# PSUM bank plan of the Swin block reworked: probability transposes and the second LayerNorm's transposes share the score banks, with new TensorE waits and a reordered VectorE step

A Trainium2 kernel in raw Bass, reviewed for correctness before it was run.

## The reference

~~~python
import numpy as np
import jax
import jax.numpy as jnp
def _softmax(x, axis=-1):
    return jax.nn.softmax(x, axis=axis)
def _gelu(x):
    return jax.nn.gelu(x, approximate=True)
def _silu(x):
    return jax.nn.silu(x)
def _sigmoid(x):
    return jax.nn.sigmoid(x)
def _layernorm(x, axis=-1, eps=1e-5):
    m = jnp.mean(x, axis=axis, keepdims=True)
    v = jnp.var(x, axis=axis, keepdims=True)
    return (x - m) / jnp.sqrt(v + eps)
def _scatter_add(tgt, idx, src, axis=0):
    return tgt.at[idx].add(src)
def _segment_sum(src, seg, n):
    return jax.ops.segment_sum(src, seg, n)
kernel_name = 'mk_conv_seq_d1_conv_nhwc192_7ff0d2'
def setup_inputs(seed: int = 0):
    np.random.seed(seed)
    _w = jnp.asarray
    def _rec_inputs():
        import jax
        import jax.numpy as jnp
        _gk = jax.random.key(seed)
        x = -0.0004039 + 1 * jax.random.normal(jax.random.fold_in(_gk, 1), (16, 64, 64, 192), jnp.float32)
        return x
    x = _rec_inputs()
    def _L0_conv_setup():
        import jax, jax.numpy as jnp
        import numpy as np
        B, H, W, C = (16, 64, 64, 192)
        HEAD_DIM, N_HEADS, P = (32, 6, 8)
        SHIFT = P // 2
        EPS = 1e-05
        def _layernorm(x, g, b):
            mu = jnp.mean(x, -1, keepdims=True)
            var = jnp.mean((x - mu) ** 2, -1, keepdims=True)
            return (x - mu) * jax.lax.rsqrt(var + EPS) * g + b
        def _rel_bias(rel_pos):
            coords = np.stack(np.meshgrid(np.arange(P), np.arange(P), indexing='ij'), -1).reshape(-1, 2)
            rel = coords[:, None] - coords[None, :] + P - 1
            return rel_pos[:, rel[..., 0], rel[..., 1]]
        def _shift_mask():
            hw, ww = (H // P, W // P)
            m = np.zeros((hw, ww, P, P, P, P), dtype=bool)
            s = P - SHIFT
            m[-1, :, :s, :, s:, :] = True
            m[-1, :, s:, :, :s, :] = True
            m[:, -1, :, :s, :, s:] = True
            m[:, -1, :, s:, :, :s] = True
            return m.reshape(hw * ww, P * P, P * P)
        key = jax.random.key(seed)
        ks = jax.random.split(key, 8)
        f32 = jnp.float32
        rn = lambda k, shape: jax.random.normal(k, shape, f32) * 0.02
        return {'x': jax.random.normal(ks[0], (B, H, W, C), f32), 'g1': jnp.ones((C,), f32), 'b1': jnp.zeros((C,), f32), 'w_qkv': rn(ks[1], (C, 3 * C)), 'b_qkv': jnp.zeros((3 * C,), f32), 'rel_pos': rn(ks[2], (N_HEADS, 2 * P - 1, 2 * P - 1)), 'w_proj': rn(ks[3], (C, C)), 'b_proj': jnp.zeros((C,), f32), 'g2': jnp.ones((C,), f32), 'b2': jnp.zeros((C,), f32), 'w_mlp1': rn(ks[4], (C, 4 * C)), 'b_mlp1': jnp.zeros((4 * C,), f32), 'w_mlp2': rn(ks[5], (4 * C, C)), 'b_mlp2': jnp.zeros((C,), f32)}
    _L0_conv_all = _L0_conv_setup()
    _L0_conv_in = {k: v for k, v in _L0_conv_all.items() if k in ('g1', 'b1', 'w_qkv', 'b_qkv', 'rel_pos', 'w_proj', 'b_proj', 'g2', 'b2', 'w_mlp1', 'b_mlp1', 'w_mlp2', 'b_mlp2', )}
    del _L0_conv_all
    return {
        "x": x,
        "L0_conv_g1": _L0_conv_in["g1"],
        "L0_conv_b1": _L0_conv_in["b1"],
        "L0_conv_w_qkv": _L0_conv_in["w_qkv"],
        "L0_conv_b_qkv": _L0_conv_in["b_qkv"],
        "L0_conv_rel_pos": _L0_conv_in["rel_pos"],
        "L0_conv_w_proj": _L0_conv_in["w_proj"],
        "L0_conv_b_proj": _L0_conv_in["b_proj"],
        "L0_conv_g2": _L0_conv_in["g2"],
        "L0_conv_b2": _L0_conv_in["b2"],
        "L0_conv_w_mlp1": _L0_conv_in["w_mlp1"],
        "L0_conv_b_mlp1": _L0_conv_in["b_mlp1"],
        "L0_conv_w_mlp2": _L0_conv_in["w_mlp2"],
        "L0_conv_b_mlp2": _L0_conv_in["b_mlp2"],
    }
def reference(x, L0_conv_g1, L0_conv_b1, L0_conv_w_qkv, L0_conv_b_qkv, L0_conv_rel_pos, L0_conv_w_proj, L0_conv_b_proj, L0_conv_g2, L0_conv_b2, L0_conv_w_mlp1, L0_conv_b_mlp1, L0_conv_w_mlp2, L0_conv_b_mlp2):
    import jax
    import jax.numpy as jnp
    def _L0_conv_ref(x, g1, b1, w_qkv, b_qkv, rel_pos, w_proj, b_proj, g2, b2, w_mlp1, b_mlp1, w_mlp2, b_mlp2):
        import jax, jax.numpy as jnp
        import numpy as np
        B, H, W, C = (16, 64, 64, 192)
        HEAD_DIM, N_HEADS, P = (32, 6, 8)
        SHIFT = P // 2
        EPS = 1e-05
        def _layernorm(x, g, b):
            mu = jnp.mean(x, -1, keepdims=True)
            var = jnp.mean((x - mu) ** 2, -1, keepdims=True)
            return (x - mu) * jax.lax.rsqrt(var + EPS) * g + b
        def _rel_bias(rel_pos):
            coords = np.stack(np.meshgrid(np.arange(P), np.arange(P), indexing='ij'), -1).reshape(-1, 2)
            rel = coords[:, None] - coords[None, :] + P - 1
            return rel_pos[:, rel[..., 0], rel[..., 1]]
        def _shift_mask():
            hw, ww = (H // P, W // P)
            m = np.zeros((hw, ww, P, P, P, P), dtype=bool)
            s = P - SHIFT
            m[-1, :, :s, :, s:, :] = True
            m[-1, :, s:, :, :s, :] = True
            m[:, -1, :, :s, :, s:] = True
            m[:, -1, :, s:, :, :s] = True
            return m.reshape(hw * ww, P * P, P * P)
        hw, ww = (H // P, W // P)
        nw, pp = (hw * ww, P * P)
        h = _layernorm(x, g1, b1)
        h = jnp.roll(h, (-SHIFT, -SHIFT), axis=(1, 2))
        h = h.reshape(B, hw, P, ww, P, C).transpose(0, 1, 3, 2, 4, 5).reshape(B, nw, pp, C)
        qkv = (h @ w_qkv + b_qkv).reshape(B, nw, pp, 3, N_HEADS, HEAD_DIM)
        q, k, v = (qkv[..., 0, :, :], qkv[..., 1, :, :], qkv[..., 2, :, :])
        sim = jnp.einsum('bnphd,bnqhd->bhnpq', q, k) * HEAD_DIM ** (-0.5)
        sim = sim + _rel_bias(rel_pos)[None, :, None]
        mask = jnp.asarray(_shift_mask())[None, None]
        sim = jnp.where(mask, -jnp.inf, sim)
        probs = jax.nn.softmax(sim, axis=-1)
        attn = jnp.einsum('bhnpq,bnqhd->bnphd', probs, v).reshape(B, nw, pp, C)
        attn = attn @ w_proj + b_proj
        attn = attn.reshape(B, hw, ww, P, P, C).transpose(0, 1, 3, 2, 4, 5).reshape(B, H, W, C)
        attn = jnp.roll(attn, (SHIFT, SHIFT), axis=(1, 2))
        x = x + attn
        h = _layernorm(x, g2, b2)
        h = jax.nn.gelu(h @ w_mlp1 + b_mlp1, approximate=False)
        x = x + (h @ w_mlp2 + b_mlp2)
        return x
    def _gn(v, G=32, eps=1e-5):
        B_, H_, W_, C_ = v.shape
        g = v.reshape(B_, H_, W_, G, C_ // G)
        m = jnp.mean(g, axis=(1, 2, 4), keepdims=True)
        s = jnp.var(g, axis=(1, 2, 4), keepdims=True)
        return ((g - m) / jnp.sqrt(s + eps)).reshape(v.shape)
    def _ln_c(v, eps=1e-6):
        m = jnp.mean(v, axis=-1, keepdims=True)
        s = jnp.var(v, axis=-1, keepdims=True)
        return (v - m) / jnp.sqrt(s + eps)
    def _ln_t(v, eps=1e-5):
        m = jnp.mean(v, axis=-1, keepdims=True)
        s = jnp.var(v, axis=-1, keepdims=True)
        return (v - m) / jnp.sqrt(s + eps)
    def _to_tokens(v):
        B_, H_, W_, C_ = v.shape
        return v.reshape(B_, H_ * W_, C_)
    def _from_tokens(t, like):
        return t.reshape(like.shape)
    x = _L0_conv_ref(x, L0_conv_g1, L0_conv_b1, L0_conv_w_qkv, L0_conv_b_qkv, L0_conv_rel_pos, L0_conv_w_proj, L0_conv_b_proj, L0_conv_g2, L0_conv_b2, L0_conv_w_mlp1, L0_conv_b_mlp1, L0_conv_w_mlp2, L0_conv_b_mlp2)
    return x
_drawn_inputs = setup_inputs
def setup_inputs(seed=0):
    import zlib
    import numpy as np
    out = dict(_drawn_inputs(seed))
    spreads = {'L0_conv_g1': (1.0, 0.6),
     'L0_conv_b1': (0.0, 0.8),
     'L0_conv_b_qkv': (0.0, 0.3),
     'L0_conv_b_proj': (0.0, 0.1),
     'L0_conv_g2': (1.0, 0.6),
     'L0_conv_b2': (0.0, 0.8),
     'L0_conv_b_mlp1': (0.0, 0.1),
     'L0_conv_b_mlp2': (0.0, 0.1)}
    factors = {'L0_conv_w_qkv': 4.172, 'L0_conv_rel_pos': 8.0}
    for name, (base, spread) in spreads.items():
        noise = np.random.default_rng([zlib.crc32(name.encode()), seed]).standard_normal(out[name].shape)
        drawn = base * np.exp(spread * noise) if base else spread * noise
        out[name] = jnp.asarray(drawn.astype(out[name].dtype))
    for name, factor in factors.items():
        out[name] = (out[name] * factor).astype(out[name].dtype)
    return out
~~~

## The kernel before

This version passed the check below.

~~~python
from contextlib import ExitStack
import numpy as np
import concourse.bass as bass
from concourse import mybir
F32 = mybir.dt.float32
F32R = mybir.dt.float32r
ALU = mybir.AluOpType
ACT = mybir.ActivationFunctionType
AX_X = mybir.AxisListType.X
P = 128
B, H, W, C = 16, 64, 64, 192
HEADS, HD, WIN = 6, 32, 8
SHIFT = WIN // 2
WT = WIN * WIN
NWIN = W // WIN
T = WIN * W
NT = T // P
G = B * H // WIN
GPI = H // WIN
CB = C - P
HID = 4 * C
NH1 = HID // P
EPS = 1e-5
QSCALE = HD ** -0.5
MASKED = -1e30
HEAD_SETS = (slice(0, 4), slice(4, 6))
def swin_block(nc, x, wqkv, bqkv, ln, rel, mask, wproj, bproj, w1, b1, w2, b2, ident, out):
    with ExitStack() as ctx:
        def sb(name, shape, dt=F32):
            return ctx.enter_context(nc.sbuf_tensor(name, shape, dt))
        def sem(name):
            return ctx.enter_context(nc.semaphore(name))
        scores = ctx.enter_context(nc.psum_tensor("scores", [P, 4, 512], F32))
        ring = ctx.enter_context(nc.psum_tensor("ring", [P, 4, 512], F32))
        (PV0, PV1, TA1, TB1, PJ0, PJ1, QK0, QK1, QK2, V0, V1, V2, V3, Y0, Y1, Y2, TA2, TB2, Y3,
         H0, H1, H2, H3, PT0, PT1, PT2, H4, H5) = [ring[:, i % 4, :] for i in range(28)]
        qk_bank, v_bank, y_bank = (QK0, QK1, QK2), (V0, V1, V2, V3), (Y0, Y1, Y2, Y3)
        hid_bank, pt_bank, pj_bank = (H0, H1, H2, H3, H4, H5), (PT0, PT1, PT2), (PJ0, PJ1)
        eye = sb("eye", [P, P])
        raw_qkv = sb("raw_qkv", [P, 2, 3 * C])
        raw_w1 = sb("raw_w1", [P, 2, HID])
        lncol = sb("lncol", [P, 8])
        qkv_w = sb("qkv_w", [P, 2, 2, 3 * C], F32R)
        qkv_hi, qkv_lo = qkv_w[:, :, 0, :], qkv_w[:, :, 1, :]
        w1_hi = sb("w1_hi", [P, 2, HID], F32R)
        w1_lo = sb("w1_lo", [P, 2, HID], F32R)
        raw_w2 = sb("raw_w2", [P, NH1, C])
        w2_w = sb("w2_w", [P, NH1, 2, C], F32R)
        wp = sb("wp", [P, 2, C])
        bqkv_col = sb("bqkv_col", [P, 5])
        bias_qkv = sb("bias_qkv", [P, 5])
        b1_col = sb("b1_col", [P, NH1])
        bias_hid = sb("bias_hid", [P, NH1])
        bproj_all = sb("bproj_all", [P, C])
        b2_all = sb("b2_all", [P, C])
        rel_sb = sb("rel_sb", [P, HEADS, 4 * WT])
        mask_sb = sb("mask_sb", [P, 2, 4 * WT])
        bias_att = sb("bias_att", [P, 2, HEADS, 4 * WT])
        mhalf = sb("mhalf", [P, NT])
        xin = sb("xin", [P, NT, C])
        xres = sb("xres", [P, NT, C])
        stats = sb("stats", [P, 2, NT, 6])
        mv = sb("mv", [P, 2, NT, 2])
        veps = sb("veps", [P, 2, NT])
        rstd = sb("rstd", [P, 2, NT])
        xn = sb("xn", [P, 2, NT, 2 * P])
        hA_hi = sb("hA_hi", [P, T], F32R)
        hA_lo = sb("hA_lo", [P, T], F32R)
        hB = sb("hB", [P, T], F32R)
        mA_hi = sb("mA_hi", [P, T], F32R)
        mA_lo = sb("mA_lo", [P, T], F32R)
        mB = sb("mB", [P, T], F32R)
        qT = sb("qT", [P, 2, T])
        kT = sb("kT", [P, 2, T])
        vt = sb("vt", [P, NT, C])
        prob = sb("prob", [P, HEADS, 4 * WT])
        pmax = sb("pmax", [P, HEADS * 4])
        psum_ = sb("psum_", [P, HEADS * 4])
        prec = sb("prec", [P, HEADS * 4])
        pT = sb("pT", [P, HEADS, NT, P])
        attT = sb("attT", [P, 2, T])
        x2 = sb("x2", [P, NT, C])
        x2b = sb("x2b", [P, NT, C])
        hid = sb("hid", [P, NH1, T])
        hid_hi = sb("hid_hi", [P, NH1, T], F32R)
        hid_lo = sb("hid_lo", [P, NH1, T], F32R)
        yt = sb("yt", [P, NT, C])
        consts_in = sem("consts_in")
        prep_w = sem("prep_w")
        prep_mm = sem("prep_mm")
        prep_bias = sem("prep_bias")
        prep_att = sem("prep_att")
        prep_half = sem("prep_half")
        passed = sem("passed")
        x_in = sem("x_in")
        ln_stats = [sem("ln1_stats"), sem("ln2_stats")]
        ln_mv = [sem("ln1_mv"), sem("ln2_mv")]
        ln_eps = [sem("ln1_eps"), sem("ln2_eps")]
        ln_rstd = [sem("ln1_rstd"), sem("ln2_rstd")]
        ln_norm = [sem("ln1_norm"), sem("ln2_norm")]
        ln_dup = [sem("ln1_dup"), sem("ln2_dup")]
        xres_set = sem("xres_set")
        x2b_set = sem("x2b_set")
        turned = [sem("turned1"), sem("turned2")]
        hi_set = [sem("hi1_set"), sem("hi2_set")]
        lo_set = [sem("lo1_set"), sem("lo2_set")]
        qk_mm = sem("qk_mm")
        qk_set = sem("qk_set")
        v_mm = sem("v_mm")
        v_part = sem("v_part")
        v_set = sem("v_set")
        s_mm = sem("s_mm")
        s_biased = sem("s_biased")
        s_max = sem("s_max")
        s_less = sem("s_less")
        p_exp = sem("p_exp")
        p_sum = sem("p_sum")
        p_rec = sem("p_rec")
        p_norm = sem("p_norm")
        pt_mm = sem("pt_mm")
        pt_set = [sem("pt_set0"), sem("pt_set1")]
        pt_zero = sem("pt_zero")
        pv_mm = sem("pv_mm")
        att_set = [sem("attA_set"), sem("attB_set")]
        proj_mm = sem("proj_mm")
        x2_set = sem("x2_set")
        hid_mm = sem("hid_mm")
        hid_set = sem("hid_set")
        hid_split = [sem("hid_hi_set"), sem("hid_lo_set")]
        y_mm = sem("y_mm")
        y_part = sem("y_part")
        y_set = sem("y_set")
        y_out = sem("y_out")
        half_rows = SHIFT * W
        x_halves = x.rearrange("b (r i) w c -> (b r) (i w) c", i=SHIFT)
        out_halves = out.rearrange("b (r i) w c -> (b r) (i w) c", i=SHIFT)
        tiles_of_half = half_rows // P
        def half_at(g, half):
            at = (g >> 3) * (2 * GPI) + ((2 * (g & 7) + 1 + half) & (2 * GPI - 1))
            return at if isinstance(g, int) else nc.s_assert_within(at, 0, 2 * GPI * B - 1)
        def after(eng, s, value):
            if isinstance(value, int) and value <= 0:
                return
            eng.wait_ge(s, value)
        def wait_alone(eng, s, value):
            eng.wait_ge(s, value)
            if not isinstance(value, int):
                eng.sem_inc(passed, 1)
        def ww_cols(ap):
            rows = ap.rearrange("p (i c) -> p i c", c=W)
            regular = rows[:, :, SHIFT:W - SHIFT].rearrange("p i (w j) -> p w i j", j=WIN)
            ends = rows.rearrange("p i (h j) -> p i h j", j=SHIFT)
            wrapped = ends[:, :, 0:2 * NWIN:2 * NWIN - 1, :]
            return regular, wrapped
        def win_cols(ap):
            wins = ap.rearrange("p (w i j) -> p w i j", w=NWIN, j=WIN)
            regular = wins[:, 0:NWIN - 1]
            wrapped = wins[:, NWIN - 1].rearrange("p i (h j) -> p i h j", j=SHIFT)
            return regular, wrapped
        block = ctx.enter_context(nc.Block())
        @block.sync
        def _(sp):
            def load(g):
                after(sp, ln_norm[0], g)
                after(sp, xres_set, g)
                for half in range(2):
                    sp.dma_start(
                        xin[:, half * tiles_of_half:(half + 1) * tiles_of_half, :],
                        x_halves[half_at(g, half)].rearrange("(t p) c -> p t c", p=P),
                    ).then_inc(x_in, 16)
            def store(g):
                for half in range(2):
                    at = half_at(g, half)
                    wait_alone(sp, y_set, NT * g + 2 * (half + 1))
                    sp.dma_start(
                        out_halves[at].rearrange("(t p) c -> p t c", p=P),
                        yt[:, half * tiles_of_half:(half + 1) * tiles_of_half, :],
                    ).then_inc(y_out, 16)
            load(0)
            for dst, src in (
                (lncol[:], ln), (raw_qkv[:], wqkv), (bqkv_col[:], bqkv), (eye[:], ident),
                (rel_sb[:], rel), (mask_sb[:], mask), (wp[:], wproj),
                (bproj_all[:], bproj.partition_broadcast(P)), (raw_w1[:], w1), (b1_col[:], b1),
                (raw_w2[:], w2), (b2_all[:], b2.partition_broadcast(P)),
            ):
                sp.dma_start(dst, src).then_inc(consts_in, 16)
            load(1)
            load(2)
            with sp.Fori(1, G - 2) as g:
                load(g + 2)
                store(g - 1)
            store(G - 3)
            store(G - 2)
            store(G - 1)
            sp.wait_ge(y_out, 32 * G)
        @block.tensor
        def _(pe):
            def mm(dst, lhs, rhs, first=True, last=True):
                return pe.matmul(dst, lhs, rhs, start=first, stop=last)
            def prep():
                pe.wait_ge(consts_in, 12 * 16)
                col = 0
                for m, (a, n, at) in enumerate(((0, P, 0), (P, P, 0), (2 * P, CB, 0), (2 * P + CB, CB, CB),
                                                (2 * C, P, 0), (2 * C + P, CB, 0))):
                    col = m if m < 3 else m - 1
                    dst = TA1[at:at + n, col:col + 1]
                    mm(dst, raw_qkv[:, 0, a:a + n], lncol[:, 2:3], True, False)
                    mm(dst, raw_qkv[0:CB, 1, a:a + n], lncol[0:CB, 3:4], False, True)
                for m in range(NH1):
                    dst = TB1[:, m:m + 1]
                    mm(dst, raw_w1[:, 0, m * P:(m + 1) * P], lncol[:, 6:7], True, False)
                    last = mm(dst, raw_w1[0:CB, 1, m * P:(m + 1) * P], lncol[0:CB, 7:8], False, True)
                last.then_inc(prep_mm, 1)
            def turn(g, n, bank_a, bank_b):
                pe.wait_ge(ln_dup[n], g + 1)
                for part, bank in ((0, bank_a), (1, bank_b)):
                    for t in range(NT):
                        last = pe.transpose(bank[:, t * P:(t + 1) * P],
                                            xn[:, n, t, part * P:(part + 1) * P], eye[:])
                    last.then_inc(turned[n], 1)
            def product(dst, w_hi, w_lo, m, a_hi, a_lo, b):
                cols = slice(m * P, (m + 1) * P)
                mm(dst, w_hi[:, 0, cols], a_hi, True, False)
                mm(dst, w_lo[:, 0, cols], a_hi, False, False)
                mm(dst, w_hi[:, 0, cols], a_lo, False, False)
                mm(dst, w_hi[:, 1, cols], b, False, False)
                return mm(dst, w_lo[:, 1, cols], b, False, True)
            def turn1(g):
                after(pe, hid_set, NH1 * (g - 1))
                turn(g, 0, TA1, TB1)
            def v_tile(t):
                cols, at = slice(2 * C, 3 * C), slice(t * P, (t + 1) * P)
                both = v_bank[t][:, 0:2 * C]
                mm(both, hA_hi[:, at], qkv_w[:, 0, :, cols], True, False)
                mm(both, hB[:, at], qkv_w[:, 1, :, cols], False, False)
                return mm(both[:, 0:C], hA_lo[:, at], qkv_hi[:, 0, cols], False, True)
            def score_part(heads, tt, w):
                for tp in range(2):
                    for h in heads:
                        ww = 4 * tt + 2 * tp + w
                        r = h % 4
                        rows = slice(HD * r, HD * (r + 1))
                        at = (h // 4) * 4 * WT + (2 * tt + w) * WT
                        last = mm(scores[WT * tp:WT * (tp + 1), r, at:at + WT],
                                  qT[rows, h // 4, ww * WT:(ww + 1) * WT],
                                  kT[rows, h // 4, ww * WT:(ww + 1) * WT])
                return last
            def front(g):
                pe.wait_ge(hi_set[0], 2 * g + 2)
                pe.wait_ge(lo_set[0], 2 * g + 2)
                for m in range(3):
                    if m == 2:
                        after(pe, x2_set, 2 * g - 1)
                    product(qk_bank[m], qkv_hi, qkv_lo, m, hA_hi[:], hA_lo[:], hB[:]).then_inc(qk_mm, 1)
                pe.wait_ge(qk_set, 3 * g + 2)
                after(pe, s_biased, 2 * g)
                for t in range(NT):
                    last = score_part((0, 1, 2, 3), t // 2, t % 2)
                    if t == NT - 1:
                        last.then_inc(s_mm, 1)
                        pe.wait_ge(qk_set, 3 * g + 3)
                    if t == 0:
                        after(pe, x2_set, 2 * g)
                    v_tile(t).then_inc(v_mm, 1)
            def front_end(g):
                pe.wait_ge(s_biased, 2 * g + 1)
                for t in range(NT):
                    last = score_part((4, 5), t // 2, t % 2)
                last.then_inc(s_mm, 1)
            def turn_probs(g):
                for n in range(3):
                    after(pe, hid_set, NH1 * (g - 1) + 1 + n)
                    pe.wait_ge(p_norm, 2 * g + 1 + n // 2)
                    for v in range(2):
                        for tt in range(2):
                            last = pe.transpose(
                                pt_bank[n][:, (2 * v + tt) * P:(2 * v + tt + 1) * P],
                                prob[:, 2 * n + v, tt * 2 * WT:(tt + 1) * 2 * WT], eye[:])
                    last.then_inc(pt_mm, 1)
            def back(g):
                for heads, n in ((range(4), 2), (range(4, HEADS), 3)):
                    pe.wait_ge(pt_set[0], 3 * g + n)
                    wait_alone(pe, pt_set[1], 3 * g + n)
                    if n == 2:
                        pe.wait_ge(v_set, NT * g + NT)
                    for t in range(NT):
                        for h in heads:
                            last = mm((PV0, PV1)[h // 4][HD * (h % 4):HD * (h % 4 + 1), t * P:(t + 1) * P],
                                      vt[:, t, h * HD:(h + 1) * HD], pT[:, h, t, :])
                last.then_inc(pv_mm, 1)
            def project(g):
                for n in range(2):
                    for u in range(2):
                        t = slice((2 * n + u) * P, (2 * n + u + 1) * P)
                        dst = pj_bank[n][:, u * C:(u + 1) * C]
                        pe.wait_ge(att_set[0], g + 1)
                        mm(dst, attT[:, 0, t], wp[:, 0, :], True, False)
                        pe.wait_ge(att_set[1], g + 1)
                        last = mm(dst, attT[0:CB, 1, t], wp[0:CB, 1, :], False, True)
                    last.then_inc(proj_mm, 1)
            def y_tile(g, t, scores_of=None):
                at = slice(t * P, (t + 1) * P)
                both = y_bank[t][:, 0:2 * C]
                pe.wait_ge(hid_split[0], NH1 * g + NH1)
                for m in range(NH1):
                    mm(both, hid_hi[:, m, at], w2_w[:, m, :, :], m == 0, False)
                if scores_of is not None:
                    front_end(scores_of)
                pe.wait_ge(hid_split[1], NH1 * g + NH1)
                for m in range(NH1):
                    last = mm(both[:, 0:C], hid_lo[:, m, at], w2_w[:, m, 0, :], False, m == NH1 - 1)
                last.then_inc(y_mm, 1)
            def mlp2(g, front_ran):
                if front_ran:
                    for t in range(NT - 1):
                        pe.wait_ge(v_set, NT * g + 2 * NT + t + 1)
                        y_tile(g, t, g + 2 if t == 0 else None)
                    pe.wait_ge(v_set, NT * g + 3 * NT)
                else:
                    pe.wait_ge(x2_set, 2 * g + 4)
                    for t in range(NT - 1):
                        y_tile(g, t)
                pe.wait_ge(y_set, NT * g + 1)
                turn(g + 1, 1, TA2, TB2)
                pe.wait_ge(y_set, NT * g + 2)
                y_tile(g, NT - 1)
            def mlp1(g, woven):
                after(pe, y_set, NT * g - 1)
                pe.wait_ge(hi_set[1], 2 * g + 1)
                cols = slice(0, P)
                mm(H0, w1_hi[:, 0, cols], mA_hi[:], True, False)
                mm(H0, w1_lo[:, 0, cols], mA_hi[:], False, False)
                pe.wait_ge(hi_set[1], 2 * g + 2)
                pe.wait_ge(lo_set[1], 2 * g + 1)
                mm(H0, w1_hi[:, 0, cols], mA_lo[:], False, False)
                pe.wait_ge(lo_set[1], 2 * g + 2)
                mm(H0, w1_hi[:, 1, cols], mB[:], False, False)
                mm(H0, w1_lo[:, 1, cols], mB[:], False, True).then_inc(hid_mm, 1)
                for m in range(1, NH1):
                    if m == 3:
                        after(pe, y_set, NT * g)
                    if m == 4:
                        if woven:
                            turn_probs(g + 1)
                        pe.wait_ge(hid_set, NH1 * g + 4)
                    if m == 5 and woven:
                        pe.wait_ge(pt_set[0], 3 * g + 4)
                        wait_alone(pe, pt_set[1], 3 * g + 4)
                    product(hid_bank[m], w1_hi, w1_lo, m, mA_hi[:], mA_lo[:], mB[:]).then_inc(hid_mm, 1)
            prep()
            pe.wait_ge(prep_bias, 1)
            pe.wait_ge(prep_w, 1)
            turn1(0)
            front(0)
            front_end(0)
            turn_probs(0)
            back(0)
            turn1(1)
            project(0)
            front(1)
            front_end(1)
            pe.wait_ge(v_set, 2 * NT)
            turn(0, 1, TA2, TB2)
            mlp1(0, True)
            with pe.Fori(1, G - 1) as g:
                back(g)
                turn1(g + 1)
                project(g)
                front(g + 1)
                mlp2(g - 1, True)
                mlp1(g, True)
            back(G - 1)
            project(G - 1)
            mlp2(G - 2, False)
            mlp1(G - 1, False)
            for t in range(NT):
                if t == NT - 1:
                    pe.wait_ge(y_set, NT * (G - 1) + 2)
                y_tile(G - 1, t)
        @block.scalar
        def _(act):
            def copy_probs(g):
                for n in range(3):
                    act.wait_ge(pt_mm, 3 * g + 1 + n)
                    act.copy(pT[0:WT, 2 * n:2 * n + 2, :, 0:WT].rearrange("p h t q -> p (h t) q"),
                             pt_bank[n][0:WT, :].rearrange("p (x q) -> p x q", q=WT)).then_inc(pt_set[0], 1)
            def back(g):
                act.wait_ge(pv_mm, g + 1)
                for dst, src in zip(ww_cols(attT[0:CB, 1, :]), win_cols(PV1[0:CB, :])):
                    last = act.activation(dst, src, ACT.Identity, bias=bias_qkv[0:CB, 4:5])
                last.then_inc(att_set[1], 1)
            def front(g):
                for n, (bank, dst) in enumerate(((TA1, hA_hi), (TB1, hB))):
                    act.wait_ge(turned[0], 2 * g + 1 + n)
                    src_r, src_w = ww_cols(bank)
                    dst_r, dst_w = win_cols(dst[:])
                    act.copy(dst_r, src_r)
                    act.copy(dst_w, src_w).then_inc(hi_set[0], 1)
                for m in range(3):
                    act.wait_ge(qk_mm, 3 * g + 1 + m)
                    if m < 2:
                        act.activation((qT, kT)[m][:, 0, :], qk_bank[m], ACT.Identity,
                                       bias=bias_qkv[:, m:m + 1]).then_inc(qk_set, 1)
                    else:
                        act.activation(qT[0:CB, 1, :], qk_bank[m][0:CB, :], ACT.Identity,
                                       bias=bias_qkv[0:CB, m:m + 1])
                        act.activation(kT[0:CB, 1, :], qk_bank[m][CB:P, :], ACT.Identity,
                                       bias=bias_qkv[CB:P, m:m + 1]).then_inc(qk_set, 1)
                for t in range(NT):
                    act.wait_ge(v_mm, NT * g + 1 + t)
                    act.copy(vt[:, t, :], v_bank[t][:, 0:C]).then_inc(v_part, 1)
            def exps(g):
                for n, hs in enumerate(HEAD_SETS):
                    act.wait_ge(s_less, 2 * g + 1 + n)
                    act.activation(prob[:, hs], prob[:, hs], ACT.Exp).then_inc(p_exp, 1)
            def mlp1(g, woven):
                for n, (bank, dst) in enumerate(((TA2, mA_hi), (TB2, mB))):
                    act.wait_ge(turned[1], 2 * g + 1 + n)
                    act.copy(dst[:], bank).then_inc(hi_set[1], 1)
                after(act, y_mm, NT * g)
                def high(m):
                    act.wait_ge(hid_set, NH1 * g + m + 1)
                    act.copy(hid_hi[:, m, :], hid[:, m, :]).then_inc(hid_split[0], 1)
                for m in range(NH1):
                    if m == 4 and woven:
                        copy_probs(g + 1)
                    act.wait_ge(hid_mm, NH1 * g + 1 + m)
                    act.activation(hid[:, m, :], hid_bank[m], ACT.Gelu,
                                   bias=bias_hid[:, m:m + 1]).then_inc(hid_set, 1)
                    if m > 0:
                        high(m - 1)
                high(NH1 - 1)
            act.wait_ge(prep_bias, 1)
            act.wait_ge(pt_zero, 1)
            front(0)
            exps(0)
            copy_probs(0)
            back(0)
            front(1)
            exps(1)
            mlp1(0, True)
            with act.Fori(1, G - 1) as g:
                back(g)
                front(g + 1)
                exps(g + 1)
                mlp1(g, True)
            back(G - 1)
            mlp1(G - 1, False)
        @block.vector
        def _(dve):
            def prep():
                dve.memset(mhalf[:], -0.5).then_inc(prep_half, 1)
                dve.memset(pT[:].bitcast(mybir.dt.uint32), 0).then_inc(pt_zero, 1)
                dve.wait_ge(pt_zero, 1)
                dve.wait_ge(consts_in, 12 * 16)
                for n in range(2):
                    for a, b, s in ((0, P, QSCALE), (P, 2 * P, 1.0), (2 * P, 2 * P + CB, QSCALE),
                                    (2 * P + CB, 3 * C, 1.0)):
                        dve.tensor_scalar(qkv_hi[:, n, a:b], raw_qkv[:, n, a:b], lncol[:, n:n + 1], s,
                                          ALU.mult, ALU.mult)
                    dve.tensor_scalar(w1_hi[:, n, :], raw_w1[:, n, :], lncol[:, 4 + n:5 + n], None, ALU.mult)
                dve.tensor_copy(w2_w[:, :, 0, :], raw_w2[:])
                dve.wait_ge(prep_mm, 1)
                for n in range(2):
                    for a, b, s in ((0, P, QSCALE), (P, 2 * P, 1.0), (2 * P, 2 * P + CB, QSCALE),
                                    (2 * P + CB, 3 * C, 1.0)):
                        dve.tensor_scalar(raw_qkv[:, n, a:b], raw_qkv[:, n, a:b], lncol[:, n:n + 1], s,
                                          ALU.mult, ALU.mult)
                    last = dve.tensor_scalar(raw_w1[:, n, :], raw_w1[:, n, :], lncol[:, 4 + n:5 + n], None,
                                             ALU.mult)
                last.then_inc(prep_w, 1)
                dve.wait_ge(prep_w, 1)
                dve.tensor_tensor(qkv_lo[:], raw_qkv[:], qkv_hi[:], ALU.subtract)
                dve.tensor_tensor(w1_lo[:], raw_w1[:], w1_hi[:], ALU.subtract)
                dve.tensor_tensor(w2_w[:, :, 1, :], raw_w2[:], w2_w[:, :, 0, :], ALU.subtract)
                dve.tensor_tensor(bias_qkv[:, 0:4], TA1[:, 0:4], bqkv_col[:, 0:4], ALU.add)
                dve.tensor_tensor(bias_qkv[0:CB, 4:5], TA1[0:CB, 4:5], bqkv_col[0:CB, 4:5], ALU.add)
                dve.tensor_tensor(bias_hid[:], TB1[:, 0:NH1], b1_col[:], ALU.add).then_inc(prep_w, 1)
                dve.wait_ge(prep_w, 2)
                dve.tensor_scalar(bias_qkv[:, 0:1], bias_qkv[:, 0:1], QSCALE, None, ALU.mult)
                dve.tensor_scalar(bias_qkv[0:CB, 2:3], bias_qkv[0:CB, 2:3], QSCALE, None,
                                  ALU.mult).then_inc(prep_bias, 1)
                for kind in range(2):
                    for h in range(HEADS):
                        last = dve.tensor_tensor(bias_att[:, kind, h, :], rel_sb[:, h, :],
                                                 mask_sb[:, kind, :], ALU.add)
                last.then_inc(prep_att, 1)
            def moments(g, n, src):
                for t in range(NT):
                    last = dve.bn_stats(stats[:, n, t, :], src[:, t, :])
                last.then_inc(ln_stats[n], 1)
                wait_alone(dve, ln_stats[n], g + 1)
                for t in range(NT):
                    last = dve.bn_aggr(mv[:, n, t, :], stats[:, n, t, :])
                last.then_inc(ln_mv[n], 1)
            def normalise(g, n, src):
                after(dve, turned[n], 2 * g)
                dve.wait_ge(ln_rstd[n], g + 1)
                for t in range(NT):
                    last = dve.tensor_scalar(xn[:, n, t, 0:C], src[:, t, :], mv[:, n, t, 0:1],
                                             rstd[:, n, t:t + 1], ALU.subtract, ALU.mult)
                last.then_inc(ln_norm[n], 1)
                dve.wait_ge(ln_norm[n], g + 1)
                dve.tensor_copy(xn[:, n, :, C:2 * P], xn[:, n, :, P:C]).then_inc(ln_dup[n], 1)
            def moments1(g):
                dve.wait_ge(x_in, 32 * g + 32)
                moments(g, 0, xin)
            def copy_probs(g):
                for n in range(3):
                    dve.wait_ge(pt_mm, 3 * g + 1 + n)
                    dve.tensor_copy(pT[WT:P, 2 * n:2 * n + 2, :, WT:P].rearrange("p h t q -> p (h t) q"),
                                    pt_bank[n][WT:P, :].rearrange("p (x q) -> p x q", q=WT)).then_inc(pt_set[1], 1)
            def back(g):
                dve.wait_ge(pv_mm, g + 1)
                for dst, src in zip(ww_cols(attT[:, 0, :]), win_cols(PV0)):
                    last = dve.tensor_scalar(dst, src, bias_qkv[:, 3:4], None, ALU.add)
                last.then_inc(att_set[0], 1)
            def residual(g):
                after(dve, x2b_set, g)
                dve.wait_ge(xres_set, g + 1)
                for n in range(2):
                    dve.wait_ge(proj_mm, 2 * g + 1 + n)
                    dve.tensor_tensor(x2[:, 2 * n:2 * n + 2, :], xres[:, 2 * n:2 * n + 2, :],
                                      pj_bank[n][:, 0:2 * C].rearrange("p (t c) -> p t c", c=C),
                                      ALU.add).then_inc(x2_set, 1)
                dve.wait_ge(x2_set, 2 * g + 2)
                moments(g, 1, x2)
            def low1(g):
                dve.wait_ge(hi_set[0], 2 * g + 1)
                for (d, s, h) in zip(win_cols(hA_lo[:]), ww_cols(TA1), win_cols(hA_hi[:])):
                    last = dve.tensor_tensor(d, s, h, ALU.subtract)
                last.then_inc(lo_set[0], 1)
                dve.wait_ge(hi_set[0], 2 * g + 2)
                for (d, s, h) in zip(win_cols(hB[CB:P, :]), ww_cols(TB1[CB:P, :]), win_cols(hB[CB:P, :])):
                    last = dve.tensor_tensor(d, s, h, ALU.subtract)
                last.then_inc(lo_set[0], 1)
            def values(g, t):
                dve.wait_ge(v_part, NT * g + 1 + t)
                dve.tensor_tensor(vt[:, t, :], vt[:, t, :], v_bank[t][:, C:2 * C], ALU.add).then_inc(v_set, 1)
            def prob_rows(n):
                hs = HEAD_SETS[n]
                rows = slice(hs.start * 4, hs.stop * 4)
                p3 = prob[:, hs, :].rearrange("p h (w k) -> p (h w) k", k=WT)
                return rows, p3
            def biased(g, n):
                last_row = ((g & 7) + 1) >> 3
                src = (scores[:, 0:4, 0:4 * WT], scores[:, 0:2, 4 * WT:8 * WT])[n]
                dve.wait_ge(s_mm, 2 * g + 1 + n)
                dve.tensor_tensor(prob[:, HEAD_SETS[n], :], src, bias_att[:, last_row, HEAD_SETS[n], :],
                                  ALU.add).then_inc(s_biased, 1)
            def less_max(g, n):
                rows, p3 = prob_rows(n)
                dve.wait_ge(s_biased, 2 * g + 1 + n)
                dve.tensor_reduce(pmax[:, rows], p3, AX_X, ALU.max).then_inc(s_max, 1)
                dve.wait_ge(s_max, 2 * g + 1 + n)
                dve.tensor_tensor(p3, p3, pmax[:, rows].unsqueeze(2).broadcast_to([P, rows.stop - rows.start, WT]),
                                  ALU.subtract).then_inc(s_less, 1)
            def sums(g, n):
                rows, p3 = prob_rows(n)
                dve.wait_ge(p_exp, 2 * g + 1 + n)
                dve.tensor_reduce(psum_[:, rows], p3, AX_X, ALU.add).then_inc(p_sum, 1)
                dve.wait_ge(p_sum, 2 * g + 1 + n)
                dve.reciprocal(prec[:, rows], psum_[:, rows]).then_inc(p_rec, 1)
            def mlp_lo(g):
                dve.wait_ge(hi_set[1], 2 * g + 1)
                dve.tensor_tensor(mA_lo[:], TA2, mA_hi[:], ALU.subtract).then_inc(lo_set[1], 1)
                dve.wait_ge(hi_set[1], 2 * g + 2)
                dve.tensor_tensor(mB[CB:P, :], TB2[CB:P, :], mB[CB:P, :], ALU.subtract).then_inc(lo_set[1], 1)
            def result(g, t):
                if t == 0:
                    dve.wait_ge(x2b_set, g + 1)
                    after(dve, y_out, 32 * g)
                dve.wait_ge(y_mm, NT * g + 1 + t)
                dve.tensor_tensor(yt[:, t, :], x2b[:, t, :], y_bank[t][:, 0:C], ALU.add).then_inc(y_part, 1)
                dve.wait_ge(y_part, NT * g + 1 + t)
                dve.tensor_tensor(yt[:, t, :], yt[:, t, :], y_bank[t][:, C:2 * C], ALU.add).then_inc(y_set, 1)
            def steps(g, first=False, last=False, x_after=True):
                back(g)
                if not last:
                    low1(g + 1)
                residual(g)
                if last:
                    normalise(g, 1, x2)
                else:
                    values(g + 1, 0)
                    normalise(g, 1, x2)
                    values(g + 1, 1)
                    biased(g + 1, 0)
                    values(g + 1, 2)
                    values(g + 1, 3)
                    less_max(g + 1, 0)
                    biased(g + 1, 1)
                    less_max(g + 1, 1)
                if not first:
                    result(g - 1, 0)
                    result(g - 1, 1)
                if not last:
                    sums(g + 1, 0)
                if not first:
                    result(g - 1, 2)
                mlp_lo(g)
                if not first:
                    result(g - 1, 3)
                if not last:
                    sums(g + 1, 1)
                if x_after and not last:
                    moments1(g + 2)
                if not last:
                    copy_probs(g + 1)
                if x_after and not last:
                    normalise(g + 2, 0, xin)
            prep()
            moments1(0)
            normalise(0, 0, xin)
            low1(0)
            for t in range(NT):
                values(0, t)
            dve.wait_ge(prep_att, 1)
            for n in range(2):
                biased(0, n)
                less_max(0, n)
            moments1(1)
            sums(0, 0)
            sums(0, 1)
            normalise(1, 0, xin)
            copy_probs(0)
            steps(0, first=True)
            with dve.Fori(1, G - 2) as g:
                steps(g)
            steps(G - 2, x_after=False)
            steps(G - 1, last=True)
            for t in range(NT):
                result(G - 1, t)
        @block.gpsimd
        def _(pool):
            def scale(g, n):
                wait_alone(pool, ln_mv[n], g + 1)
                pool.tensor_scalar(veps[:, n, :], mv[:, n, :, 1], EPS, None, ALU.add).then_inc(ln_eps[n], 1)
                pool.wait_ge(ln_eps[n], g + 1)
                pool.tensor_tensor(rstd[:, n, :], veps[:, n, :], mhalf[:], ALU.pow).then_inc(ln_rstd[n], 1)
            def keep_x(g):
                pool.wait_ge(x_in, 32 * g + 32)
                after(pool, x2_set, 2 * g)
                pool.tensor_tensor(xres[:], xin[:], bproj_all[:].unsqueeze(1).broadcast_to([P, NT, C]),
                                   ALU.add).then_inc(xres_set, 1)
            def keep_x2(g):
                after(pool, y_set, NT * g)
                pool.tensor_tensor(x2b[:], x2[:], b2_all[:].unsqueeze(1).broadcast_to([P, NT, C]),
                                   ALU.add).then_inc(x2b_set, 1)
            def probs(g):
                for n, hs in enumerate(HEAD_SETS):
                    rows = slice(hs.start * 4, hs.stop * 4)
                    p3 = prob[:, hs, :].rearrange("p h (w k) -> p (h w) k", k=WT)
                    pool.wait_ge(p_rec, 2 * g + 1 + n)
                    pool.tensor_tensor(p3, p3, prec[:, rows].unsqueeze(2).broadcast_to([P, rows.stop - rows.start, WT]),
                                       ALU.mult).then_inc(p_norm, 1)
            def low(g):
                for m in range(NH1):
                    pool.wait_ge(hid_split[0], NH1 * g + m + 1)
                    pool.tensor_tensor(hid_lo[:, m, :], hid[:, m, :], hid_hi[:, m, :],
                                       ALU.subtract).then_inc(hid_split[1], 1)
            pool.wait_ge(prep_half, 1)
            scale(0, 0)
            pool.wait_ge(consts_in, 12 * 16)
            keep_x(0)
            scale(1, 0)
            probs(0)
            with pool.Fori(0, G - 2) as g:
                scale(g, 1)
                keep_x(g + 1)
                probs(g + 1)
                scale(g + 2, 0)
                keep_x2(g)
                low(g)
            scale(G - 2, 1)
            keep_x(G - 1)
            probs(G - 1)
            keep_x2(G - 2)
            low(G - 2)
            scale(G - 1, 1)
            keep_x2(G - 1)
            low(G - 1)
def _token(win_kind):
    i, j = np.meshgrid(np.arange(WIN), np.arange(WIN), indexing="ij")
    if win_kind == "wrapped":
        j = (j + SHIFT) % WIN
    return i.ravel(), j.ravel()
def _places():
    iq = np.zeros((P, 4 * WT), np.int64)
    jq, ik, jk, wrap = iq.copy(), iq.copy(), iq.copy(), np.zeros((P, 4 * WT), bool)
    for tp in range(2):
        for tt in range(2):
            for w in range(2):
                last = 4 * tt + 2 * tp + w == NWIN - 1
                i, j = _token("wrapped" if last else "regular")
                rows, cols = slice(WT * tp, WT * (tp + 1)), slice((2 * tt + w) * WT, (2 * tt + w + 1) * WT)
                iq[rows, cols], jq[rows, cols] = i[:, None], j[:, None]
                ik[rows, cols], jk[rows, cols] = i[None, :], j[None, :]
                wrap[rows, cols] = last
    return iq, jq, ik, jk, wrap
def _lay_out(inputs):
    a = {k: np.asarray(v) for k, v in inputs.items()}
    f = np.float32
    p = "L0_conv_"
    def two_parts(w):
        return np.ascontiguousarray(np.stack([w[:P], np.concatenate([w[P:], w[P:]])], 1))
    def two_cols(v):
        return np.stack([v[:P], np.concatenate([v[P:], v[P:]])], 1)
    order = np.concatenate([np.arange(0, P), np.arange(C, C + P), np.arange(P, C), np.arange(C + P, 2 * C),
                            np.arange(2 * C, 3 * C)])
    bq = a[p + "b_qkv"][order]
    zeros = np.zeros(CB, f)
    bqkv = np.stack([bq[0:P], bq[P:2 * P], bq[2 * P:3 * P], bq[2 * C:2 * C + P],
                     np.concatenate([bq[2 * C + P:], zeros])], 1)
    ln = np.concatenate([two_cols(a[p + n]) for n in ("g1", "b1", "g2", "b2")], 1)
    iq, jq, ik, jk, wrap = _places()
    rel = a[p + "rel_pos"][:, iq - ik + WIN - 1, jq - jk + WIN - 1].transpose(1, 0, 2)
    across_cols = wrap & ((jq < SHIFT) != (jk < SHIFT))
    across_rows = (iq < SHIFT) != (ik < SHIFT)
    mask = np.stack([across_cols, across_cols | across_rows], 1).astype(f) * f(MASKED)
    c = np.ascontiguousarray
    return {
        "x": c(a["x"]), "wqkv": two_parts(a[p + "w_qkv"][:, order]), "bqkv": c(bqkv), "ln": c(ln),
        "rel": c(rel), "mask": c(mask), "wproj": two_parts(a[p + "w_proj"]), "bproj": c(a[p + "b_proj"]),
        "w1": two_parts(a[p + "w_mlp1"]), "b1": c(a[p + "b_mlp1"].reshape(NH1, P).T),
        "w2": c(a[p + "w_mlp2"].reshape(NH1, P, C).transpose(1, 0, 2)), "b2": c(a[p + "b_mlp2"]),
        "ident": np.eye(P, dtype=f),
    }
def kernel(**inputs):
    import concourse.bacc as bacc
    from concourse.bass_utils import run_bass_kernel_spmd
    arrays = _lay_out(inputs)
    nc = bacc.Bacc("TRN2", target_bir_lowering=False, num_devices=1)
    args = {k: nc.dram_tensor(f"in_{k}", v.shape, F32, kind="ExternalInput").ap() for k, v in arrays.items()}
    out = nc.dram_tensor("out", (B, H, W, C), F32, kind="ExternalOutput").ap()
    swin_block(nc, out=out, **args)
    r = run_bass_kernel_spmd(nc, [{f"in_{k}": v for k, v in arrays.items()}], core_ids=[0])
    return r.results[0]["out"]
~~~

## The change

The score banks stand idle for much of each trip, so `PT0`, `PT1`, `TA2` and `TB2` move into them and the four-bank ring rotates over 24 uses instead of 28. `Y0` to `Y3` then occupy four different banks, and the MLP output tiles no longer wait for one another. The TensorE waits are rewritten to match the new predecessor of each bank. `pv_mm` counts each half of the value product so that VectorE can start on `PV0` early, and `mlp_lo` moves ahead of three of the four `result` calls.

~~~diff
--- before.py
+++ after.py
@@ -31,10 +31,11 @@
         def sem(name):
             return ctx.enter_context(nc.semaphore(name))
         scores = ctx.enter_context(nc.psum_tensor("scores", [P, 4, 512], F32))
         ring = ctx.enter_context(nc.psum_tensor("ring", [P, 4, 512], F32))
-        (PV0, PV1, TA1, TB1, PJ0, PJ1, QK0, QK1, QK2, V0, V1, V2, V3, Y0, Y1, Y2, TA2, TB2, Y3,
-         H0, H1, H2, H3, PT0, PT1, PT2, H4, H5) = [ring[:, i % 4, :] for i in range(28)]
+        PT0, PT1, TA2, TB2 = [scores[:, i, :] for i in range(4)]
+        (PV0, PV1, TA1, TB1, PJ0, PJ1, QK0, QK1, QK2, V0, V1, V2, V3, Y0, Y1, Y2, Y3,
+         H0, H1, H2, H3, PT2, H4, H5) = [ring[:, i % 4, :] for i in range(24)]
         qk_bank, v_bank, y_bank = (QK0, QK1, QK2), (V0, V1, V2, V3), (Y0, Y1, Y2, Y3)
         hid_bank, pt_bank, pj_bank = (H0, H1, H2, H3, H4, H5), (PT0, PT1, PT2), (PJ0, PJ1)
         eye = sb("eye", [P, P])
         raw_qkv = sb("raw_qkv", [P, 2, 3 * C])
@@ -268,10 +269,11 @@
                     last = score_part((4, 5), t // 2, t % 2)
                 last.then_inc(s_mm, 1)
             def turn_probs(g):
                 for n in range(3):
-                    after(pe, hid_set, NH1 * (g - 1) + 1 + n)
                     pe.wait_ge(p_norm, 2 * g + 1 + n // 2)
+                    if n == 2:
+                        after(pe, hid_set, NH1 * (g - 1) + 1)
                     for v in range(2):
                         for tt in range(2):
                             last = pe.transpose(
                                 pt_bank[n][:, (2 * v + tt) * P:(2 * v + tt + 1) * P],
@@ -282,13 +284,14 @@
                     pe.wait_ge(pt_set[0], 3 * g + n)
                     wait_alone(pe, pt_set[1], 3 * g + n)
                     if n == 2:
                         pe.wait_ge(v_set, NT * g + NT)
+                        after(pe, hid_set, NH1 * (g - 1) + 4)
                     for t in range(NT):
                         for h in heads:
                             last = mm((PV0, PV1)[h // 4][HD * (h % 4):HD * (h % 4 + 1), t * P:(t + 1) * P],
                                       vt[:, t, h * HD:(h + 1) * HD], pT[:, h, t, :])
-                last.then_inc(pv_mm, 1)
+                    last.then_inc(pv_mm, 1)
             def project(g):
                 for n in range(2):
                     for u in range(2):
                         t = slice((2 * n + u) * P, (2 * n + u + 1) * P)
@@ -297,36 +300,31 @@
                         mm(dst, attT[:, 0, t], wp[:, 0, :], True, False)
                         pe.wait_ge(att_set[1], g + 1)
                         last = mm(dst, attT[0:CB, 1, t], wp[0:CB, 1, :], False, True)
                     last.then_inc(proj_mm, 1)
-            def y_tile(g, t, scores_of=None):
+            def y_tile(g, t):
                 at = slice(t * P, (t + 1) * P)
                 both = y_bank[t][:, 0:2 * C]
                 pe.wait_ge(hid_split[0], NH1 * g + NH1)
                 for m in range(NH1):
                     mm(both, hid_hi[:, m, at], w2_w[:, m, :, :], m == 0, False)
-                if scores_of is not None:
-                    front_end(scores_of)
                 pe.wait_ge(hid_split[1], NH1 * g + NH1)
                 for m in range(NH1):
                     last = mm(both[:, 0:C], hid_lo[:, m, at], w2_w[:, m, 0, :], False, m == NH1 - 1)
                 last.then_inc(y_mm, 1)
             def mlp2(g, front_ran):
-                if front_ran:
-                    for t in range(NT - 1):
+                if not front_ran:
+                    pe.wait_ge(x2_set, 2 * g + 4)
+                for t in range(NT):
+                    if t == NT - 1:
+                        turn(g + 1, 1, TA2, TB2)
+                    if front_ran:
                         pe.wait_ge(v_set, NT * g + 2 * NT + t + 1)
-                        y_tile(g, t, g + 2 if t == 0 else None)
-                    pe.wait_ge(v_set, NT * g + 3 * NT)
-                else:
-                    pe.wait_ge(x2_set, 2 * g + 4)
-                    for t in range(NT - 1):
-                        y_tile(g, t)
-                pe.wait_ge(y_set, NT * g + 1)
-                turn(g + 1, 1, TA2, TB2)
-                pe.wait_ge(y_set, NT * g + 2)
-                y_tile(g, NT - 1)
+                    y_tile(g, t)
+                    if front_ran and t == 0:
+                        front_end(g + 2)
             def mlp1(g, woven):
-                after(pe, y_set, NT * g - 1)
+                after(pe, y_set, NT * (g - 1) + 1)
                 pe.wait_ge(hi_set[1], 2 * g + 1)
                 cols = slice(0, P)
                 mm(H0, w1_hi[:, 0, cols], mA_hi[:], True, False)
                 mm(H0, w1_lo[:, 0, cols], mA_hi[:], False, False)
@@ -336,17 +334,15 @@
                 pe.wait_ge(lo_set[1], 2 * g + 2)
                 mm(H0, w1_hi[:, 1, cols], mB[:], False, False)
                 mm(H0, w1_lo[:, 1, cols], mB[:], False, True).then_inc(hid_mm, 1)
                 for m in range(1, NH1):
-                    if m == 3:
-                        after(pe, y_set, NT * g)
+                    if m < NT:
+                        after(pe, y_set, NT * (g - 1) + m + 1)
                     if m == 4:
                         if woven:
                             turn_probs(g + 1)
-                        pe.wait_ge(hid_set, NH1 * g + 4)
-                    if m == 5 and woven:
-                        pe.wait_ge(pt_set[0], 3 * g + 4)
-                        wait_alone(pe, pt_set[1], 3 * g + 4)
+                    if m >= 4:
+                        pe.wait_ge(hid_set, NH1 * g + m - 2)
                     product(hid_bank[m], w1_hi, w1_lo, m, mA_hi[:], mA_lo[:], mB[:]).then_inc(hid_mm, 1)
             prep()
             pe.wait_ge(prep_bias, 1)
             pe.wait_ge(prep_w, 1)
@@ -373,10 +369,8 @@
             project(G - 1)
             mlp2(G - 2, False)
             mlp1(G - 1, False)
             for t in range(NT):
-                if t == NT - 1:
-                    pe.wait_ge(y_set, NT * (G - 1) + 2)
                 y_tile(G - 1, t)
         @block.scalar
         def _(act):
             def copy_probs(g):
@@ -384,9 +378,9 @@
                     act.wait_ge(pt_mm, 3 * g + 1 + n)
                     act.copy(pT[0:WT, 2 * n:2 * n + 2, :, 0:WT].rearrange("p h t q -> p (h t) q"),
                              pt_bank[n][0:WT, :].rearrange("p (x q) -> p x q", q=WT)).then_inc(pt_set[0], 1)
             def back(g):
-                act.wait_ge(pv_mm, g + 1)
+                act.wait_ge(pv_mm, 2 * g + 2)
                 for dst, src in zip(ww_cols(attT[0:CB, 1, :]), win_cols(PV1[0:CB, :])):
                     last = act.activation(dst, src, ACT.Identity, bias=bias_qkv[0:CB, 4:5])
                 last.then_inc(att_set[1], 1)
             def front(g):
@@ -510,9 +504,9 @@
                     dve.wait_ge(pt_mm, 3 * g + 1 + n)
                     dve.tensor_copy(pT[WT:P, 2 * n:2 * n + 2, :, WT:P].rearrange("p h t q -> p (h t) q"),
                                     pt_bank[n][WT:P, :].rearrange("p (x q) -> p x q", q=WT)).then_inc(pt_set[1], 1)
             def back(g):
-                dve.wait_ge(pv_mm, g + 1)
+                dve.wait_ge(pv_mm, 2 * g + 1)
                 for dst, src in zip(ww_cols(attT[:, 0, :]), win_cols(PV0)):
                     last = dve.tensor_scalar(dst, src, bias_qkv[:, 3:4], None, ALU.add)
                 last.then_inc(att_set[0], 1)
             def residual(g):
@@ -592,18 +586,19 @@
                     biased(g + 1, 1)
                     less_max(g + 1, 1)
                 if not first:
                     result(g - 1, 0)
+                mlp_lo(g)
+                if not first:
                     result(g - 1, 1)
                 if not last:
                     sums(g + 1, 0)
                 if not first:
                     result(g - 1, 2)
-                mlp_lo(g)
+                if not last:
+                    sums(g + 1, 1)
                 if not first:
                     result(g - 1, 3)
-                if not last:
-                    sums(g + 1, 1)
                 if x_after and not last:
                     moments1(g + 2)
                 if not last:
                     copy_probs(g + 1)
~~~

## The check

The check is the build for the chip, then a run in the instruction-level simulator with its race detector on. The run must end, and the outputs must be finite and agree with the reference within bounds. The ways it can end:

A. it passes
B. a data race: two accesses to the same memory (SBUF, PSUM or DRAM) that nothing orders, a PSUM bank conflict among them
C. a semaphore race: a wait that different increments can meet, or an increment or clear that is not ordered with a wait and can change what the wait sees
D. deadlock or hang: instructions wait on each other for ever, whether the build finds the cycle, the simulator stops, or the run times out
E. NaN or inf turns up in an output or on the way
F. wrong values: finite, but they differ from the reference by more than the check allows
G. a read of memory that was never written or still holds another tile's data, or an access out of bounds
H. the build refuses the kernel: no space, an operand or instruction that the hardware rules do not allow, or a check of the builder such as low-precision accumulation
I. the chip stops the program with an error

## The review, before the run

Bank map after the change, with r = `ring` and s = `scores`. Each line gives the order of use in trip g.
- r0: PV0, PJ0, QK2, V3, Y3, H3.
- r1: PV1, PJ1, V0, Y0, H0, PT2.
- r2: TA1, QK0, V1, Y1, H1, H4.
- r3: TB1, QK1, V2, Y2, H2, H5.
- s0, s1: scores (heads 0 and 1, then 4 and 5), then PT0, PT1.
- s2, s3: scores (heads 2 and 3), then TA2, TB2.

The Trainium skill's PSUM page says two engines collide per bank and quadrant, whatever the columns. Each handover therefore needs its own order.

**Score banks (least trusted).**
- PT0 and PT1 of g+1 overwrite s0 and s1, which `biased(g+1, 1)` also reads. TensorE waits only for the first half, `p_norm >= 2(g+1)+1`. That still suffices: `less_max(g+1, 1)` waits for `s_biased` before `sums(g+1, 0)` runs, and that leads through `p_rec` and the pool to `p_norm`. The prologue has the same order.
- TA2 and TB2 of g overwrite s2 and s3. `front_end(g+1)` has already waited for `s_biased >= 2(g+1)+1`, and heads 4 and 5 touch only s0 and s1. `biased(g+1, 1)` reads `scores[:, 0:2, ...]`, so a concurrent `turn` meets it in no bank. The prologue's `front_end(1)` covers `turn(0, ...)`.
- Scores of g+2 follow PT0 and PT1 of g+1: `back(g+1)` waits for both `pt_set` counts. They follow TA2 and TB2 of g: `mlp1(g)` waits for `hi_set[1]` and `lo_set[1]` at 2g+2.

**Ring.**
- PV0 after H3: `after(pe, hid_set, NH1 * (g - 1) + 4)` is exactly the fourth Gelu.
- PV1 after PT2: `pt_set` at 3g+3, both engines.
- PT2 after H0: `hid_set` at 6g+1 for `turn_probs(g+1)`. In the prologue PT2 follows V0(0); `p_norm >= 2` lies behind `values(0, t)`.
- H4 after H1 and H5 after H2: `NH1 * g + m - 2` gives 6g+2 and 6g+3.
- H0 to H3 after Y0 to Y3: `y_set` at 4(g-1)+m+1, same bank for each m. For g = 0 these are -3 to 0 and are skipped; `v_set >= 8` covers that case.
- Yt after Vt: `v_set` at 4g+5+t within trip g. TA1 and TB1 still wait for all six Gelus.
- PJ, QK and V handovers keep their banks and waits.
- Epilogue: Y1 and Y2 of G-2 follow H4 and H5, and `hid_split[0] >= 6(G-1)` implies all Gelus were read. `x2_set >= 2G` covers PJ0 and PJ1. The last `y_tile` calls have four distinct banks.

**`pv_mm`.** It now rises by two per group. VectorE waits for 2g+1 and reads PV0; ScalarE waits for 2g+2 and reads PV1. There is no other waiter. PV0 and PV1 are different banks, so an early VectorE read beside the PV1 matmuls is safe.

**Deadlock.**
- `front_end(g+1)` now follows the whole of `y_tile(g-1, 0)`, so `biased(g+1, 1)` depends on `low(g-1)`. That needs only ScalarE's trip g-1 and VectorE's `steps(g-1)`.
- `mlp_lo(g)` needs `turn(g, 1)`, which needs `normalise(g, 1)`, `values(g+1, 0..2)` and two more y tiles, but no `y_set`. ScalarE reaches the copy after `exps(g+1)`, whose `s_less` comes earlier on VectorE.
- H1 waits for `result(g-1, 1)`, which follows `mlp_lo(g)`. H0 needs only `result(g-1, 0)`, which precedes it.
- `sums(g+1, 1)` before `result(g-1, 3)` needs `p_exp`, already past.
- `copy_probs` needs `turn_probs(g+1)`, behind H3 and `y_set` 4g, both available by then.

**SBUF reuse.** `mA_hi` is ordered by `turned[1]`, `hid` and `hid_lo` by `y_mm`, `prob` by `s_mm`, `attT` by TensorE order before `pv_mm`. None relied on a removed wait.

**Shapes and build.** 24 names match `range(24)`. Every new view is one 512-column fp32 bank. The new wait expressions have forms already used inside the loops. Dropping the `wait_alone` at m == 5 also removes, in the loop, an increment of `passed`, which nothing waits on.

**Numerics.** The arithmetic is the same. Every score matmul starts its own group, so old bits or data from the transposes do not enter.

Chances: A 0.90, B 0.04, C 0.01, D 0.02, E 0.005, F 0.01, G 0.005, H 0.01, I 0.00.

Forecast: A.

## The result

The version passed the check.

## Which parts matter

Each of these was run through the same check:

- the change without its part at lines 301 to 328 (from `def y_tile(g, t, scores_of=None):`) of the kernel before: passed the check
- the change without its part at lines 340 to 348 (from `if m == 3:`) of the kernel before: failed with a data race ("PsumBankConflict: PSUM bank conflict (core 0): PE WRITE(ring) and the earlier DVE READ(ring) both use PSUM bank 6, partitions 0-31, and nothing orders them: the earlier instruction is DVE instruction #179 and engine PE is only synchronized with DVE instructions through #178. Two engines may not access one 2048-byte PSUM bank within the same 32-partition quadrant at the same time, reads included and whether or not their bytes overlap (here partitions 0-127 on DVE and 0-127 on PE): the bank is one single-ported RAM per partition and the hardware does not a")
- the change without its part at lines 377 to 388 (from `if t == NT - 1:`) of the kernel before: failed with a data race ("PsumBankConflict: PSUM bank conflict (core 0): Activation READ(ring) and the earlier PE WRITE(ring) both use PSUM bank 5, partitions 0-31, and nothing orders them: the earlier instruction is PE instruction #142 and engine Activation is only synchronized with PE instructions through #135. Two engines may not access one 2048-byte PSUM bank within the same 32-partition quadrant at the same time, reads included and whether or not their bytes overlap (here partitions 0-31 on PE and 0-63 on Activation): the bank is one single-ported RAM per partition and the h")

## Why

The change gives PSUM banks new predecessors, rewrites the TensorE waits to match, counts `pv_mm` twice per group and reorders VectorE steps. One rewritten TensorE wait and one rewritten ScalarE wait are shown to be needed. One rewritten region is shown not to be needed for the pass.

**Hidden banks after the Y tiles.** By the index list, Y0 to Y3 lie in `ring` banks 1, 2, 3 and 0, and H0 to H3 in the same four. H0 follows `after(pe, y_set, NT * (g - 1) + 1)`. H1 to H3 follow `after(pe, y_set, NT * (g - 1) + m + 1)`, so each H waits for the `result` that read its own bank.

With that second wait put back to the old `if m == 3` form (the same part also restored the old `hid_set` and `pt_set` waits of `mlp1`, which only add order), the run fails on PSUM bank 6 between a TensorE write and a VectorE read. If `scores` holds banks 0 to 3, bank 6 is `ring[:, 2, :]`, where H1 follows Y1. The latest VectorE steps that TensorE had then waited for were `result(g - 1, 0)` and `mlp_lo(g)`, and both stand before `result(g - 1, 1)` in VectorE's order. The message fits this pair, though its instruction numbers are not counted out here.

**`pv_mm` counted twice per group.** The increment now stands inside the `heads, n` loop, so group g ends at 2g+2. ScalarE reads PV1 and waits with `act.wait_ge(pv_mm, 2 * g + 2)`; VectorE reads PV0 and waits for `2 * g + 1`.

With the old `g + 1` back on ScalarE, the run fails on bank 5 between a ScalarE read on partitions 0-63 and a TensorE write on 0-31. Those are the rows of `PV1[0:CB, :]` and of head 4. For g = 0 the wait for 1 is already met after the PV0 half. The same part also restored a late `y_set` wait in the epilogue, which only adds order.

**The y tiles.** With the old `y_tile`, `mlp2` and first `mlp1` wait restored, the check still passes. The old waits `NT * g + 1` and `NT * g + 2` around `turn` are stronger than the new bank plan needs. The old first wait, `NT * g - 1`, equals 4(g-1)+3 and is stronger than 4(g-1)+1.

**Score banks (no part left out here; by reading).**
- TA2 and TB2 lie in `scores` 2 and 3. `front_end` has already waited for `s_biased >= 2g+1` of its group, so heads 0 to 3 have been read. Of the score banks, `biased(g, 1)` reads only `scores[:, 0:2, ...]`.
- PT0 and PT1 lie in `scores` 0 and 1. `p_norm` follows `sums(g, 0)`, which stands after `less_max(g, 1)`, and that has waited for the second `s_biased`. Moving `sums(g, 0)` ahead of `biased(g, 1)` would break this path. Inside `mlp1` TensorE has also waited for `mlp_lo`, which stands after that `biased`, but `turn_probs(0)` in the prologue has no such second wait (not run).

**PV0 after H3.** The old `mlp1` waited for `NH1 * g + 4` before H4. That wait is now `NH1 * g + m - 2`, and the fourth Gelu is awaited in `back` by `NH1 * (g - 1) + 4`. By reading, `back` has this order already from `pt_set[0]`, because ScalarE runs `copy_probs(g)` after the fourth Gelu of trip g-1; the new wait states it directly (not run without it).

The runs do not settle whether the VectorE reordering was needed, nor whether the new plan is faster.

## On a chip

The Trainium skill's PSUM page says that the hardware neither arbitrates nor stalls on a bank and quadrant collision, but raises an error and can give wrong data, so the chip depends on the same waits that the simulator's detector accepted. No chip run and no timing is shown, so the speed of the new bank plan and the accuracy of `Exp` and `Gelu` on silicon remain open.

## The review in hindsight

The forecast was right. The deciding step was the bank map, which lists every use of each of the eight banks in order over a trip and then names the wait for each new handover. It gave "`y_set` at 4(g-1)+m+1, same bank for each m", and the run without that wait fails on the bank where H1 follows Y1.

The `pv_mm` paragraph was also decisive. It counted two increments per group, matched "VectorE waits for 2g+1 and reads PV0; ScalarE waits for 2g+2 and reads PV1", and checked that no other engine waits on the semaphore. The run with the old ScalarE count fails on PV1's bank.

The review put its least trust in the score banks. No run leaves a part out there, so its argument through `less_max`, `sums` and `p_norm` rests on reading and on the pass. Its deadlock walk agrees with the pass, and the run with the old `mlp2` ended as well. No real flaw shows.

## What to carry to other kernels

When PSUM banks are renumbered, list the uses of each bank in order over a trip, and find for every handover the wait that covers the previous readers, since one loosened wait before a row of banks may cover only the first of them. When a semaphore starts to rise more often per trip, recompute every waiter's value and check which bank each waiter reads. Two engines on one bank and quadrant need an order even when both seem finished in practice.
